# A change to a kernel

A Trainium2 kernel in raw Bass. Each change is traced through the code before it is run; then its result is given, and at the end why.

## The inputs

From the reference program:

~~~python
kernel_name = 'mk_metaformer_d4_conv_nhwc128_r4_5825f9'
~~~

The reference program's inputs, by name, type and shape:

~~~text
x: float32 [32, 16, 16, 32]
L0_conv_w_qkv: float32 [32, 384]
L0_conv_w_out: float32 [128, 32]
L0_conv_b_out: float32 [32]
L0_conv_ln_scale: float32 [32]
L0_ffn_sigma: float32 [16]
L0_ffn_phi: float32 [1024, 16]
L0_ffn_M_u: float32 [4, 3, 32, 32]
L0_ffn_M_phi_plus: float32 [4, 16, 32, 32]
L0_ffn_M_phi_minus: float32 [4, 16, 32, 32]
L0_ffn_log_weights: float32 [4]
L0_ffn_gumbel: float32 [4]
L1_conv_Wa1: float32 [32, 16]
L1_conv_ba1: float32 [16]
L1_conv_Wa2: float32 [32, 16]
L1_conv_ba2: float32 [16]
L1_conv_Wb1: float32 [32, 16]
L1_conv_bb1: float32 [16]
L1_conv_Wb2: float32 [32, 16]
L1_conv_bb2: float32 [16]
L1_conv_ln2_g: float32 [16]
L1_conv_ln2_b: float32 [16]
L1_conv_Wg: float32 [32, 32]
L1_conv_bg: float32 [32]
L1_conv_Wz: float32 [16, 32]
L1_conv_bz: float32 [32]
L1_ffn_W: float32 [32, 32]
L1_ffn_V: float32 [32, 32]
L1_ffn_gamma: float32 [32]
L1_ffn_beta: float32 [32]
L2_conv_W: float32 [9, 32, 32]
L2_ffn_gate_w: float32 [16, 32]
L2_ffn_gate_b: float32 [16]
L2_ffn_weight1: float32 [16, 33, 128]
L2_ffn_weight2: float32 [16, 129, 32]
L3_conv_W: float32 [9, 32, 32]
L3_ffn_W: float32 [32, 32]
L3_ffn_V: float32 [32, 32]
L3_ffn_gamma: float32 [32]
L3_ffn_beta: float32 [32]
~~~

## The kernel

This version passes the check below. Parts that the changes do not touch are left out, as marked.

~~~python
from contextlib import ExitStack
import concourse.bass as bass
from concourse import mybir
F32 = mybir.dt.float32
I32 = mybir.dt.int32
ALU = mybir.AluOpType
ACT = mybir.ActivationFunctionType
AX = mybir.AxisListType.X
P = 128
B, H, W, C = 32, 16, 16, 32
T = H * W
NQ = P // C
G = B // NQ
NT = T // NQ
CH = 4
CW_ = G * T // CH
QH = NT // CH
TC = T // CH
HEADS, DH = 4, 32
KF = 16
FRACS = 4
AR = 3
CT = 16
E, HID, TOPK = 16, 128, 8
TAPS = 9
# ... lines 26 to 31 stand in the diff
ROW_LN = 7
FILT_FROM = 5
ACT_BD = 3
SWEEPS = 11
SETTLED = 2.0 ** -20
CONSTS = [("centre", P), ("mean32", P), ("ones32", P), ("ident", P), ("quarter", P), ("ones", 1), ("par16", 8)]
W_ATTN = [("wv_t", P), ("wo_bd", P), ("wk", NQ * P), ("wq", NQ * P), ("bout", 1), ("lnsc", 1)]
W_STU = [("phi_cols", T), ("sigma", 1), ("lw", FRACS), ("gum", FRACS)]
W_LATE = [("wa", P), ("wb", P), ("wg", P), ("ab_bias", 4 * CT), ("bg", 1), ("wz", 8 * C), ("wz_rows", P), ("g2", 1),
          ("b2", 1), ("bz", 1),
          ("rwt0", P), ("rvt0", P), ("rgam0", 1), ("rbet0", 1), ("band0", 3 * P),
          ("rwt1", P), ("rvt1", P), ("rgam1", 1), ("rbet1", 1), ("band1", 3 * P),
          ("gwc", NQ * E), ("gb", 1), ("w2b", E)]
def width(parts):
    return sum(n for _, n in parts)
def build(nc, force_steps=False, **d):
    x, out = d["x"], d["out"]
    with ExitStack() as ctx:
        def sb(name, shape, dt=F32):
            return ctx.enter_context(nc.sbuf_tensor(name, shape, dt))
        def sem(name):
            return ctx.enter_context(nc.semaphore(name))
        xQ = sb("xQ", [P, G, T])
        xR = sb("xR", [P, NT, B])
# ... lines 56 to 62 stand in the diff
        attn_scratch = sb("attn_scratch", [P, 9216])
        N_FILT, N_RAW, N_TOEP = (AR + T) * C, FRACS * C * C, (T + T // 2 + T // 4 + T // 8) * C
        arena = sb("arena", [P, N_FILT + N_RAW + N_TOEP])
        bank = ctx.enter_context(nc.psum_tensor("bank", [P, 8, CW_], F32))
        def pack(name, parts):
            tile = sb("sb_" + name, [P, width(parts)])
            at, cols = 0, {}
            for part, n in parts:
                cols[part] = tile[:, at:at + n]
                at += n
            return tile, cols
        consts, c_ = pack("consts", CONSTS)
        centre = c_["centre"]
# ... lines 76 to 95 left out
        N_DIFF = (2 * QH - 1) * 4 * C
        diff12, diff32 = (arena[:, n * N_DIFF:(n + 1) * N_DIFF].rearrange("p (t e) -> p t e", e=C) for n in range(2))
        x01 = arena[:, 2 * N_DIFF:2 * N_DIFF + QH * B]
        both = arena[:, 2 * N_DIFF + QH * B:2 * N_DIFF + 2 * QH * B]
# ... lines 100 to 113 left out
        s = {}
        def S(name):
            if name not in s:
                s[name] = sem(name)
            return s[name]
        bankQ = bank[:, :, :].rearrange("p k (g t) -> p (k g) t", t=T)
        def chunkQ(a, j):
            return a[:, 2 * j:2 * j + 2, :]
        def tokens(a, j):
            return a[:, :, TC * j:TC * j + TC]
        def by_batch(a):
            return a.rearrange("p (g t) -> p g t", g=G)
        def flat(a, j):
# ... lines 127 to 139 stand in the diff
            pe.wait_ge(S("ln_squared"), i + 1)
            if i >= 2:
                pe.wait_ge(S("ln_logged"), i - 1)
            pe.matmul(bank[:, var_bank(i), :], mean32, sq[:, i % 2, :], start=True, stop=True)\
                .then_inc(S("ln_var"), 1)
        def ln_pe(pe, k, src, ready):
            ready(0)
            ln_centre(pe, CH * k, src(0))
            for j in range(CH):
                if j + 1 < CH:
                    ready(j + 1)
                    ln_centre(pe, CH * k + j + 1, src(j + 1))
                ln_spread(pe, CH * k + j)
# ... lines 153 to 157 left out
        def ln_rstd(act, i):
# ... lines 159 to 164 left out
            if i >= 2:
                act.wait_ge(S("ln_applied"), i - 1)
# ... lines 167 to 173 left out
        def ln_dve(dve, k, apply=None):
            for j in range(CH):
                i = CH * k + j
                dve.wait_ge(S("ln_rstd"), i + 1)
                if apply is None:
                    dve.tensor_tensor(flat(xn, j), bank[:, j, :], rs[:, i % 2, :], ALU.mult)\
                        .then_inc(S("ln_applied"), 1)
# ... lines 181 to 204 left out
        yb = xR[:, :, :].rearrange("p t b -> p (t b)")
# ... lines 206 to 210 left out
        xm = cut(G * T)
        assert at[0] == XM_END
        xmQ = by_batch(xm)
# ... lines 214 to 226 left out
        yS = cut(G * (T + 1)).rearrange("p (g t) -> p g t", g=G)
        yF = cut(G * (T + 1)).rearrange("p (g t) -> p g t", g=G)
        zs = cut(G * T)
# ... lines 230 to 234 left out
        at[0] = XM_END
        carry = cut(H * 6 * B).rearrange("p (h w b) -> p h w b", h=H, w=6)
        at[0] = 0
        lg = cut(1024).rearrange("p (j t) -> p j t", j=4)
        ex = cut(1024).rearrange("p (j t) -> p j t", j=4)
        pm = cut(1024).rearrange("p (j t) -> p j t", j=4)
        rep = cut(1024).rearrange("p (j t) -> p j t", j=4)
        mo = cut(64)
        xtok = cut(2048).rearrange("p (g h n) -> p g h n", g=G, h=2)
        pmt = cut(1024).rearrange("p (j h n) -> p j h n", j=4, h=2)
        pool_ = cut(E * B).rearrange("p (e b) -> p e b", e=E)
        hid = cut(E * B).rearrange("p (e b) -> p e b", e=E)
        moT = cut(E * B)
# ... lines 248 to 256 stand in the diff
            late = U + 3 - FILT_FROM
            extra = C // 2 - late
            def first(n):
# ... lines 260 to 268 stand in the diff
                engine.wait_ge(S("out_rows"), half + 1)
                gs = slice(G // 2 * half, G // 2 * half + G // 2)
                for q in qs:
                    engine.dma_start(out.rearrange("(g q) h w c -> q (h w) g c", q=NQ)[q]
                                     .rearrange("(r k) g c -> r g k c", k=8)[:, gs],
                                     xN[C * q:C * q + C, gs, :, :]).then_inc(S("stored"), 16)
        @block.sync
        def _(sp):
            for q in range(NQ):
                sp.dma_start(xN[C * q:C * q + C, :, :, :],
                             x.rearrange("(g q) (h v) w c -> q (h v w) g c", q=NQ, v=1)
                             [q].rearrange("(r k) g c -> r g k c", k=8)).then_inc(S("x_in"), 16)
            def load(name, dst, src):
                sp.dma_start(dst, src).then_inc(S(name), 16)
# ... lines 283 to 302 left out
        def _(pool):
            n = [0]
            def link(ins):
                n[0] += 1
                ins.then_inc(S("pool_step"), 1)
                pool.wait_ge(S("pool_step"), n[0])
# ... lines 309 to 319 left out
            link(pool.tensor_scalar(phi_cols[0:32, :], phi_cols[0:32, :], sig4[0:32, :], None, ALU.mult))
            link(pool.tensor_scalar(phi_cols[32:64, 0:T:2], phi_cols[32:64, 0:T:2], sig4[32:64, :], None, ALU.mult))
            link(pool.tensor_scalar(phi_cols[32:64, 1:T:2], phi_cols[32:64, 1:T:2], nsig4[32:64, :], None, ALU.mult))
            pool.sem_inc(S("phi_cols"), 1)
            for u in range(U):
                q_normalise(u)
                if u < FRACS - 1:
                    pool.wait_ge(S("wm_scaled"), u + 2)
                    m = wm_raw[:, u + 1, :]
                    link(pool.tensor_tensor(m, m, wm_raw[:, u, :], ALU.add))
                if u == FRACS - 2:
                    pool.sem_inc(S("wm_seg"), 1)
            pool.wait_ge(S("stu_ps"), CH)
# ... lines 333 to 362 stand in the diff
            link(pool.memset(carry[:, :, 0, :], 0.0))
            link(pool.memset(carry[:, :, 5, :], 0.0))
            pool.sem_inc(S("edges"), 1)
            add_states(0)
            add_rows(0)
            add_rows(1)
            add_states(1)
        @block.tensor
        def _(pe):
            mm = pe.matmul
            def full(ps, lhsT, rhs):
                return mm(ps, lhsT, rhs, start=True, stop=True)
            def keep_busy(n, k, cols=CW_):
                for _ in range(n):
                    full(bank[:, k, 0:cols], ident, consts[:, 0:cols])
            pe.wait_ge(S("wvo_zero"), 1)
            for _ in range(BUSY_START):
                full(bank[:, 4, :], wvo[:, 0, :], wvo[:, :, :])
            pe.wait_ge(S("consts_in"), 16)
            ln_pe(pe, 0, ln_src[0], lambda j: pe.wait_ge(S("xq_in"), j + 1))
# ... lines 383 to 395 left out
            def attn_proj(u):
                j, q = divmod(u, NQ)
                pe.wait_ge(S("ln_applied"), j + 1)
                if u == 0:
                    pe.wait_ge(S("ln_applied"), CH)
# ... lines 401 to 403 left out
                full(bank[:, 5 * (u % 2), :], wk[:, q, :], flat(xn, j)).then_inc(S("k_ps"), 1)
                if u >= 1:
                    pe.wait_ge(S("q_shift"), u)
                full(bank[:, 2, :], wq[:, q, :], flat(xn, j)).then_inc(S("q_ps"), 1)
                if u >= 1:
                    pe.wait_ge(S("v_sb"), u)
                for i in range(4):
                    last = full(bank[:, 4, i * P:(i + 1) * P], xn[:, j * CW_ + i * P:j * CW_ + (i + 1) * P],
# ... lines 412 to 440 left out
                last.then_inc(S("attn_ps"), 1)
            for i in range(U + 3):
                if i < U:
                    attn_proj(i)
                if 0 <= i - 1 < U:
                    attn_mid(i - 1)
                for m in filter_turns(i):
                    filters(m)
                if 0 <= i - 2 < U:
                    attn_ctx(i - 2)
                if 0 <= i - 3 < U:
                    attn_out(i - 3)
            def attention_done(j):
# ... lines 454 to 463 stand in the diff
                return toep[:, SEG_AT[seg] + 4 * m:SEG_AT[seg] + 4 * m + 4, :]
            def onto(k, lo, hi, lhs, cols, at, start=False, stop=False, **kw):
                return mm(bank[:, k, lo * B:hi * B], lhs, cols[:, at * B:(at + hi - lo) * B], start=start, stop=stop, **kw)
# ... lines 467 to 473 stand in the diff
            pe.wait_ge(S("stu_halves"), 3)
            for n, m in enumerate([QH] + [m for m in range(1, 2 * QH) if m != QH]):
                lo, hi = max(0, m - QH), min(QH, m)
                last = onto(3, lo, hi, lag(0, m + QH), x01, lo + QH - m, start=(n == 0), stop=(n == 2 * QH - 2))
            last.then_inc(S("both_ps"), 1)
# ... lines 479 to 485 stand in the diff
                            ln_centre(pe, CH * LN_TRI + j, tokens(xQ, j))
                        if k == bk and m == m_spread:
# ... lines 488 to 494 stand in the diff
            pe.wait_ge(S("x_stu"), CH)
            ln_centre(pe, CH * LN_TRI + CH - 1, tokens(xQ, CH - 1))
            ln_spread(pe, CH * LN_TRI + CH - 1)
            pe.wait_ge(S("w_late_in"), 16)
            pe.wait_ge(S("ln_applied"), 4 * CH)
            for k in range(2):
                for m in range(16):
                    cols = (xnH[:, m, :, :].rearrange("p g w -> p (g w)") if k == 0
                            else xmQ.rearrange("p g (h w) -> p (g h) w", w=W)[:, :, m])
                    last = full(bank[:, 4 * k + m // 4, (m % 4) * P:(m % 4 + 1) * P], cols, [wa, wb][k])
                    if m % 8 == 7:
                        last.then_inc(S("ab_ps"), 1)
            pe.wait_ge(S("a_pre"), 1)
            for j in range(CH):
                last = full(bank[:, j, :], wg, flat(xm, j))
# ... lines 510 to 540 left out
            ln_pe(pe, LN_RNN, ln_src[LN_RNN], lambda k: pe.wait_ge(S("x_tri"), k + 1))
            def wx(i, k, j):
                pe.wait_ge(S("ln_applied"), CH * k + j + 1)
                full(bank[:, j, :], rwt[i], flat([xn, xm][i], j)).then_inc(S("wx_ps"), 1)
            def rnn(i, k):
# ... lines 546 to 557 left out
                        full(bank[:, 4 + j, :], rvt[i], yS[:, 2 * j:2 * j + 2, 0:T])\
                            .then_inc(S(f"sweep_ps{i}"), 1)
                pe.wait_ge(S("settled_rows"), i + 1)
                full(bank[0:1, 0, 0:1], moved[:, CH + 1:CH + 2], ones[:, 0:1]).then_inc(S("settled_sum"), 1)
                pe.wait_ge(S("verdict"), i + 1)
                by_steps = pe.value_load(unsettled[0:1, i:i + 1], min_val=0, max_val=1)
                zt = zs.rearrange("p (g t) -> p g t", g=G)
                with pe.If(by_steps != 0):
                    with pe.Fori(0, T // 2) as t2:
                        for k2 in range(2):
                            mm(bank[:, 6 + k2, 0:G], ident, zt[:, :, bass.ds(t2 * 2 + k2, 1)], start=True, stop=False)
                            pe.wait_ge(S(f"y_step{i}"), t2 * 2 + (k2 + 1))
                            mm(bank[:, 6 + k2, 0:G], rvt[i], yF[:, :, bass.ds(t2 * 2 + k2, 1)],
# ... lines 571 to 583 stand in the diff
                        last = mm(bank[:, 4 + h % 2, 0:P], band[i][:, w, :], carry[:, h - 1, w:w + 4, :],
                                  start=(w == 0), stop=(w == 2))
                    last.then_inc(S("row_ps"), 1)
                    if h >= ROW_LN and (h - ROW_LN) % 4 == 0:
                        centre_next((h - ROW_LN) // 4)
                    elif h > ROW_LN and (h - ROW_LN) % 4 == 1:
                        ln_spread(pe, CH * (k + 1) + (h - ROW_LN) // 4)
                    else:
                        keep_busy(BUSY_ROW, 3, P)
                ln_spread(pe, CH * (k + 1) + 2)
                keep_busy(BUSY[k + 1], 4)
                if i == 1:
                    for j in range(WX_EARLY[1]):
# ... lines 597 to 599 left out
            def experts():
                pe.wait_ge(S("ln_applied"), CH * 7)
# ... lines 602 to 606 left out
                pe.wait_ge(S("ln_applied"), CH * 7)
                for g in range(G):
# ... lines 609 to 631 left out
                for e in range(E):
                    last = full(bank[:, 1, e * B:(e + 1) * B], w1[:, e, :], pool_[0:C + 1, e, :])
                last.then_inc(S("hid_ps"), 1)
                pe.wait_ge(S("hid"), 1)
                for e in range(E):
                    last = full(bank[0:C, 2, e * B:(e + 1) * B], w2[:, e, :], hid[:, e, :])
                last.then_inc(S("eo_ps"), 1)
                keep_busy(BUSY_MOE, 0)
                pe.wait_ge(S("eo_bd"), 1)
                for g in range(G):
# ... lines 642 to 651 left out
        def _(act):
            n = [0]
            def link(ins):
                n[0] += 1
                ins.then_inc(S("act_step"), 1)
                act.wait_ge(S("act_step"), n[0])
# ... lines 658 to 667 left out
            act.activation(nsig4[32:64, :], sig4[32:64, :], ACT.Copy, scale=-1.0).then_inc(S("sig4"), 1)
            act.wait_ge(S("wvo_ps"), 1)
            act.wait_ge(S("wvo_zero"), 1)
            for q in range(NQ):
                rows = slice(C * q, C * q + C)
                last = act.activation(wvo[rows, q, :], bank[rows, 6, 0:P], ACT.Copy, scale=DH ** -0.5 / T)
# ... lines 674 to 683 left out
            def a_v(u):
# ... lines 685 to 687 left out
                act.activation(vo[:, u % 2, :], bank[:, 4, :], ACT.Copy).then_inc(S("v_sb"), 1)
# ... lines 689 to 693 left out
            def a_kn(u):
# ... lines 695 to 697 left out
                act.activation(kN[:, u % 2, :], bank[:, 3, :], ACT.Copy).then_inc(S("k_rows"), 1)
            def a_y(j):
                act.wait_ge(S("attn_ps"), NQ * (j + 1))
                act.activation(flat(yb, j), bank[:, 7, :], ACT.Identity, bias=bout).then_inc(S("attn_y"), 1)
            def a_filters(m):
                act.wait_ge(S("filt_ps"), m + 1)
                act.activation(filt[:, AR:, 2 * m:2 * m + 2].rearrange("p t e -> p e t"),
                               bank[:, 1, :].rearrange("p (e t) -> p e t", e=2), ACT.Copy).then_inc(S("filt_sb"), 1)
            for i in range(U + 3):
                if i in (1, 2):
                    act.wait_ge(S("w_spec_in"), 32)
                    act.wait_ge(S("fw_done"), 1)
                    for n_ in (2 * i - 2, 2 * i - 1):
                        act.activation(wm_raw[:, n_, :], wm_raw[:, n_, :], ACT.Copy, scale=fw[:, 7, n_:n_ + 1])\
                            .then_inc(S("wm_scaled"), 1)
                if i < U:
                    a_k(i)
                if 0 <= i - 1 < U:
                    a_kn(i - 1)
                if i < U:
                    a_v(i)
                    a_q(i)
                for m in filter_turns(i):
                    a_filters(m)
# ... lines 722 to 738 stand in the diff
                ln_square(act, i)
                ln_rstd(act, i)
            def sigmoids():
                act.preload_act_table_set("sigmoid_and_others")
            sigmoids()
            act.wait_ge(S("a_in"), 1)
            act.activation(a_s[:, :], a_in[:, :].rearrange("p (h m) -> p m h", h=16), ACT.Sigmoid).then_inc(S("a_s"), 1)
            act.wait_ge(S("b_in"), 1)
            act.wait_ge(S("b_zero"), 1)
            for par in range(2):
                last = act.activation(b_s[:, par::2, W * par:W * par + W],
                                      b_in[:, :].rearrange("p (h m) -> p m h", h=16)[:, par::2, :], ACT.Sigmoid)
            last.then_inc(S("b_s"), 1)
            act.wait_ge(S("a_s"), 1)
            for g in range(ACT_BD):
                last = act.activation(a_bd[:, :, g, :], a_s.rearrange("p (m i) -> p m i", i=16), ACT.Copy,
# ... lines 755 to 759 left out
            for k in range(2):
                act.wait_ge(S("z_cols"), k + 1)
                act.activation(flat(z_cols, k), bank[:, 4 + k, :], ACT.Copy).then_inc(S("z_cols_sb"), 1)
# ... lines 763 to 768 left out
            act.activation(zT[:, :], bank[:, 6:8, :], ACT.Copy).then_inc(S("z_t"), 1)
            ln_act(act, LN_RNN)
            def rnn(i, k):
# ... lines 772 to 775 left out
                for j in range(CH):
                    act.wait_ge(S("z_in"), CH * i + j + 1)
                    act.activation(yS[:, 2 * j:2 * j + 2, 1:T + 1], flat(zs, j).rearrange("p (g t) -> p g t", g=2),
                                   ACT.Sigmoid, bias=rst[:, 11:12]).then_inc(S(f"sweep_y{i}"), 1)
                for n in range(1, SWEEPS):
                    y = yF if n == SWEEPS - 1 else yS
                    for j in range(CH):
                        act.wait_ge(S(f"sweep_pre{i}"), CH * (n - 1) + j + 1)
                        act.activation(y[:, 2 * j:2 * j + 2, 1:T + 1], pre[:, j, :].rearrange("p (g t) -> p g t", g=2),
                                       ACT.Sigmoid).then_inc(S(f"sweep_y{i}"), 1)
                act.wait_ge(S("verdict"), i + 1)
                by_steps = act.value_load(unsettled[0:1, i:i + 1], min_val=0, max_val=1)
                with act.If(by_steps != 0):
                    act.wait_ge(S(f"x_early{i}"), 1)
                    act.sem_inc(S(f"y_step{i}"), 1)
                    with act.Fori(0, T // 2) as t2:
                        for k2 in range(2):
                            act.wait_ge(S(f"v_step{i}"), t2 * 2 + (k2 + 1))
                            act.activation(yF[:, :, bass.ds(t2 * 2 + (k2 + 1), 1)], bank[:, 6 + k2, 0:G],
                                           ACT.Sigmoid).then_inc(S(f"y_step{i}"), 1)
                    act.wait_ge(S(f"y_step{i}"), T + 1)
# ... lines 797 to 803 stand in the diff
                    last.then_inc(S("back_a"), 1)
                    if j == CH - 1:
                        ln_rstd(act, CH * (k + 1) + j - 1)
                    ln_square(act, CH * (k + 1) + j)
# ... lines 808 to 816 stand in the diff
                act.activation(ex[:, j, :], lg[:, j, :], ACT.Exp, bias=mo[:, j:j + 1], accum_out=mo[:, 4 + j:5 + j])\
                    .then_inc(S("moe_exp"), 1)
            act.wait_ge(S("xtok_ps"), 1)
            act.activation(xtok.rearrange("p g h n -> p (g h n)"), bank[:, 0:4, :].rearrange("p k n -> p (k n)"), ACT.Copy).then_inc(S("xtok"), 1)
            act.preload_act_table_set("gelu_and_others")
            act.wait_ge(S("pmt_ps"), 1)
            act.activation(pmt[:, 0:2].rearrange("p j h n -> p (j h n)"), bank[:, 6, :], ACT.Copy).then_inc(S("pmt"), 1)
# ... lines 824 to 831 stand in the diff
        @block.vector
        def _(dve):
            n = [0]
            def link(ins):
                n[0] += 1
                ins.then_inc(S("dve_step"), 1)
                dve.wait_ge(S("dve_step"), n[0])
            dve.wait_ge(S("x_in"), 16 * NQ)
            for g in range(G):
                last = dve.transpose(xQ[:, g, :].rearrange("p (r k) -> p k r", k=8), xN[:, g, :, :])
                if g % 2:
                    last.then_inc(S("xq_in"), 1)
            ln_dve(dve, 0)
            dve.wait_ge(S("w_stu_in"), 16)
            link(dve.tensor_tensor(fw[:, 0, :], lw, gum, ALU.add))
# ... lines 847 to 857 left out
            dve.tensor_tensor(fw[:, 7, :], fw[:, 6, :], fw[:, 3, :], ALU.add).then_inc(S("fw_done"), 1)
# ... lines 859 to 863 left out
            def v_q(u):
# ... lines 865 to 871 left out
                dve.tensor_tensor(qs[:, u % 2, :], bank[:, 2, :], qb[:, u % 2, :], ALU.add).then_inc(S("q_shift"), 1)
            def v_qw(u):
                dve.wait_ge(S("q_exp"), u + 1)
                link(dve.tensor_reduce(out=qz[:, u % 2, :], in_=qe[:, u % 2, :].rearrange("p (k r) -> p k r", r=32),
                                       axis=AX, op=ALU.add, apply_transpose=True))
# ... lines 877 to 882 left out
            def v_ctx(u):
# ... lines 884 to 889 left out
                for h in range(HEADS):
                    rows = slice(C * h, C * h + C)
                    last = dve.tensor_tensor(cwt[rows, u % 3, :, :], heads[rows, :, h, :], rz[rows], ALU.mult)
                last.then_inc(S("ctx_sb"), 1)
            for i in range(U + 2):
                if i < U:
                    v_k(i)
                    v_q(i)
                if 0 <= i - 1 < U:
                    v_qw(i - 1)
                if 0 <= i - 2 < U:
                    v_ctx(i - 2)
            def attn_apply(j, i):
                dve.tensor_tensor(flat(xn, j), bank[:, j, :], rs[:, i % 2, :], ALU.mult).then_inc(S("ln_applied"), 1)
                dve.wait_ge(S("ln_applied"), i + 1)
# ... lines 905 to 924 stand in the diff
            def add_stu(j):
                dve.wait_ge(S("stu_ps"), j + 1)
# ... lines 927 to 933 stand in the diff
            def twice(j, i):
                h4 = xnH[:, 4 * j:4 * j + 4, :, :].rearrange("p h g w -> p g h w")
                for out_ in (tokens(xmQ, j).rearrange("p g (h w) -> p g h w", w=W), h4):
                    last = dve.tensor_tensor(out_, bank[:, j, :].rearrange("p (g h w) -> p g h w", g=G, w=W),
                                             rs[:, i % 2, :].rearrange("p (g h w) -> p g h w", g=G, w=W), ALU.mult)
                last.then_inc(S("ln_applied"), 1)
            def normalise(j):
                dve.wait_ge(S("ln_rstd"), CH * LN_TRI + j + 1)
                twice(j, CH * LN_TRI + j)
            add_stu(0)
            add_stu(1)
            normalise(0)
            normalise(1)
# ... lines 947 to 951 left out
            for k in range(2):
# ... lines 953 to 955 left out
                for half in range(2):
                    dve.wait_ge(S("ab_ps"), 2 * k + half + 1)
                    first = 4 * k + 2 * half
                    last = dve.tensor_tensor(pre4[:, 32 * half:32 * half + 32, :],
                                             bank[:, first:first + 2, :].rearrange("p k (m n) -> p (k m) n", n=2 * CT),
                                             ab_bias[:, k:k + 1, :].to_broadcast([P, 32, 2 * CT]), ALU.add)
# ... lines 962 to 973 left out
            link(dve.tensor_reduce(out=zst[:, 0, :], in_=zp, axis=AX, op=ALU.add))
            link(dve.tensor_scalar(zst[:, 0, :], zst[:, 0, :], -1.0 / CT, None, ALU.mult))
            zm = zst[:, 0, :].rearrange("p (q j o) -> p q j o", q=NQ, o=1).to_broadcast([P, NQ, 16, CT])
            dve.tensor_tensor(z4[0], zp, zm, ALU.add).then_inc(S("z_c"), 1)
            dve.wait_ge(S("bz_ps"), 1)
            dve.tensor_tensor(bz2[:, :], bank[:, 6, 0:1], bz, ALU.add).then_inc(S("bz2"), 1)
            dve.tensor_scalar(wz[:, :, :], wz[:, :, :], g2, None, ALU.mult).then_inc(S("wz_g"), 1)
            dve.wait_ge(S("z_sq"), 1)
            dve.tensor_reduce(out=zst[:, 1, :], in_=z4[1], axis=AX, op=ALU.add).then_inc(S("z_var"), 1)
# ... lines 983 to 989 left out
            def add_triangle(k):
                dve.wait_ge(S("tri_ps"), k + 1)
                up, ga, xc = (grid_cols(a, k) for a in (upd, gate, xQf))
                link(dve.scalar_tensor_tensor(out=up, in0=bank[:, k, :].rearrange("p (j n) -> p n j", j=4),
                                              scalar=bz2[:, :], in1=ga, op0=ALU.add, op1=ALU.mult))
                dve.tensor_tensor(xc, xc, up, ALU.add).then_inc(S("x_tri"), 1)
            def normalise_cols(k):
                n = CH * LN_RNN + k
                dve.wait_ge(S("ln_rstd"), n + 1)
                dve.tensor_tensor(flat(xn, k), bank[:, k, :], rs[:, n % 2, :], ALU.mult).then_inc(S("ln_applied"), 1)
# ... lines 1000 to 1003 left out
            def rnn(i, k):
                dve.wait_ge(S(["x_tri", "back_v"][i]), [CH, 2 * CH][i])
                dve.memset(yS[:, :, 0:1], 0.0)
                dve.memset(yF[:, :, 0:1], 0.0)
# ... lines 1008 to 1017 left out
                dve.tensor_tensor(rst[:, 2:3], rst[:, 3:4], mv[:, 1:2], ALU.add).then_inc(S("bn_var_in"), 1)
# ... lines 1019 to 1024 left out
                for j in range(CH):
                    if i == 0:
                        wx_cols = bank[:, 0:4, G * H * j:G * H * (j + 1)].rearrange("p k (n w) -> p n k w", w=4)
                        z_cols = flat(zs, j).rearrange("p (n k w) -> p n k w", k=4, w=4)
                    else:
                        wx_cols = bank[:, 0:4, 2 * TC * j:2 * TC * (j + 1)].rearrange("p k (g t) -> p g k t", g=2)
                        z_cols = flat(zs, j).rearrange("p (g k t) -> p g k t", g=2, k=4)
                    dve.tensor_scalar(z_cols, wx_cols, rst[:, 7:8], rst[:, 9:10], ALU.mult, ALU.add)\
                        .then_inc(S("z_in"), 1)
                dve.wait_ge(S("z_in"), CH * (i + 1))
                for n in range(1, SWEEPS):
                    for j in range(CH):
                        dve.wait_ge(S(f"sweep_ps{i}"), CH * (n - 1) + j + 1)
                        dve.tensor_tensor(pre[:, j, :], bank[:, 4 + j, :], flat(zs, j), ALU.add)\
                            .then_inc(S(f"sweep_pre{i}"), 1)
                for j in range(CH):
                    dve.wait_ge(S(f"sweep_y{i}"), CH * (SWEEPS - 1) + j + 1)
                    link(dve.tensor_tensor(pre[:, j, :].rearrange("p (g t) -> p g t", g=2),
                                           yF[:, 2 * j:2 * j + 2, 1:T + 1], yS[:, 2 * j:2 * j + 2, 1:T + 1], ALU.subtract))
                    link(dve.tensor_reduce(out=moved[:, j:j + 1], in_=pre[:, j, :], axis=AX, op=ALU.max,
                                           apply_absolute_value=True))
                link(dve.tensor_reduce(out=moved[:, CH:CH + 1], in_=moved[:, 0:CH], axis=AX, op=ALU.max))
                dve.tensor_scalar(moved[:, CH + 1:CH + 2], moved[:, CH:CH + 1], -1.0 if force_steps else SETTLED, None,
                                  ALU.is_le).then_inc(S("settled_rows"), 1)
                dve.wait_ge(S("settled_sum"), i + 1)
# ... lines 1050 to 1062 stand in the diff
                                last = dve.tensor_copy(*back(j, q, r))
                    if qs[-1] == NQ - 1:
                        last.then_inc(S("back_v"), 1)
                def normalise(j):
                    n = CH * (k + 1) + j
                    dve.wait_ge(S("ln_rstd"), n + 1)
                    dve.tensor_tensor([tokens(xmQ, j), by_batch(flat(xm, j))][i], by_batch(bank[:, j, :]),
                                      by_batch(rs[:, n % 2, :]), ALU.mult)\
                        .then_inc(S("ln_applied"), 1)
                for h in range(1, H):
# ... lines 1073 to 1079 stand in the diff
                    if h in (6, 10, 14):
                        back_half(h // 4 - 1, (2, 3))
                    if h in (9, 13):
                        normalise(h // 4 - 2)
                back_half(3, (0, 1, 2, 3))
                normalise(2)
                normalise(3)
            def experts():
                dve.wait_ge(S("gate_l"), 1)
                link(dve.tensor_scalar(lg.rearrange("p j t -> p (j t)"), bank[:, 4:6, :].rearrange("p k n -> p (k n)"), gb, None, ALU.add))
                for j in range(4):
                    dve.tensor_reduce(out=mo[:, j:j + 1], in_=lg[:, j, :], axis=AX, op=ALU.max, negate=True)\
                        .then_inc(S("moe_max"), 1)
                for j in range(4):
# ... lines 1094 to 1105 left out
                pp = bank[:, 0, :].rearrange("p (g m) -> p g m", g=G)
                for q in range(NQ):
                    last = dve.tensor_copy(pool_[0:C, :, q:B:NQ].rearrange("p e g -> p g e"),
                                           pp[C * q:C * q + C, :, E * q:E * q + E])
                last.then_inc(S("pooled"), 1)
                dve.wait_ge(S("eo_ps"), 1)
                link(dve.tensor_tensor(moT[0:C, :].rearrange("p (b e) -> p b e", e=E),
                                       bank[0:C, 2, :].rearrange("p (e b) -> p b e", e=E),
                                       w2b.rearrange("p (o e) -> p o e", o=1).to_broadcast([C, B, E]), ALU.add))
                for gg in range(2):
                    for qp in range(2):
                        m4 = moT[0:C, :].rearrange("p (j n r) -> p j n r", j=4, r=32)[:, :, 2 * gg + qp, :]
                        last = dve.transpose(moB[64 * gg + 32 * qp:64 * gg + 32 * qp + 32, :, :], m4)
                link(last)
# ... lines 1120 to 1129 stand in the diff
            scan(1, 7)
            rnn(1, 8)
            dve.wait_ge(S("x_rnn1"), 1)
            dve.wait_ge(S("xq_in"), CH)
            for g in range(G):
                last = dve.transpose(xN[:, g, :, :], xnQ[:, g, :].rearrange("p (r k) -> p k r", k=8))
                if g % (G // 2) == G // 2 - 1:
                    last.then_inc(S("out_rows"), 1)
def lay_out(x, **w):
    import numpy as np
    w = {k: np.asarray(v) for k, v in w.items()}
    f = np.float32
    def blocks(m, n=NQ):
# ... lines 1143 to 1152 left out
    def rows(v, n=P):
# ... lines 1154 to 1158 left out
    def gather(parts, table):
        for name, n in parts:
            assert table[name].shape == (P, n), (name, table[name].shape)
        return np.ascontiguousarray(np.concatenate([table[n] for n, _ in parts], axis=1))
# ... lines 1163 to 1181 left out
    stu = {"phi_cols": phi, "sigma": sigma, "lw": rows(w["L0_ffn_log_weights"]), "gum": rows(w["L0_ffn_gumbel"])}
    t = {k[len("L1_conv_"):]: v for k, v in w.items() if k.startswith("L1_conv_")}
    late = {"wa": blocks(np.concatenate([t["Wa1"], t["Wa2"]], axis=1)),
            "wb": blocks(np.concatenate([t["Wb1"], t["Wb2"]], axis=1)), "wg": blocks(t["Wg"]),
            "ab_bias": rows(np.concatenate([t["ba1"], t["ba2"], t["bb1"], t["bb2"]])), "bg": column(t["bg"]),
# ... lines 1187 to 1204 left out
def kernel(**inputs):
# ... lines 1206 to 1214 left out
    args["out"] = nc.dram_tensor("out_0", (B, H, W, C), _mybir.dt.float32, kind="ExternalOutput").ap()
# ... lines 1216 to 1218 left out
~~~

## The check

Each version is built for the chip and then run in the instruction-level simulator with its race detector on. The run must end, and the outputs must be finite and agree with the reference within bounds. A version can fail by a data race, a semaphore race, a deadlock, NaN or inf, wrong values, a read of memory that it has not written, or a refusal by the build. The simulator fills memory that was never written with NaN and refuses most reads of bytes that still belong to an earlier tile.

## Change 1, to the kernel above

~~~diff
--- before.py
+++ after.py
@@ -26,6 +26,7 @@
 LN_CONV, LN_TOK = 1e-6, 1e-5
 BUSY = {2: 6, 3: 2, 4: 1, 5: 3, 6: 1, 7: 5, 8: 0}
 BUSY_ROW = 1
+BUSY_TO_R = 3
 BUSY_START = 3
 BUSY_MOE = 2
 WX_EARLY = [0, 2]
@@ -56,7 +57,7 @@
         xN = xR[:, :, :].rearrange("p (g k) c -> p g k c", g=G)
         xn = sb("xn", [P, G * T])
         xnQ = xn[:, :].rearrange("p (g t) -> p g t", g=G)
-        xnH = xR[:, :, :].rearrange("p t b -> p (t b)").rearrange("p (h g w) -> p h g w", h=H, g=G)
+        xnH = xn[:, :].rearrange("p (h g w) -> p h g w", h=H, g=G)
         sq = sb("sq", [P, 2, CW_])
         lnv = sb("lnv", [P, 2, CW_])
         rs = sb("rs", [P, 2, CW_])
@@ -127,13 +128,16 @@
             return a[:, j * CW_:(j + 1) * CW_]
         xQf = xQ[:, :, :].rearrange("p g t -> p (g t)")
         xRf = xR[:, :, :].rearrange("p t b -> p (t b)")
+        x2f, x2 = xRf, xRf.rearrange("p (g t) -> p g t", g=G)
+        n2f, n2 = xQf, xQf.rearrange("p (t b) -> p t b", b=B)
         LN_TRI = 3
         LN_RNN = 4
+        LN_SCAN1 = 7
         def grid_cols(a, k):
             return a.rearrange("p (n j) -> p n j", j=W)[:, :, 4 * k:4 * k + 4]
         LN_EPS = [LN_CONV, LN_TOK, LN_TOK, LN_CONV, LN_TOK, LN_CONV, LN_TOK, LN_CONV, LN_TOK]
         def var_bank(i):
-            return (4 if i // CH == LN_TRI else 6) + i % 2
+            return (4 if i // CH in (LN_TRI, LN_SCAN1) else 6) + i % 2
         def ln_centre(pe, i, src):
             pe.matmul(bank[:, i % CH, :], centre, src, start=True, stop=True).then_inc(S("ln_centred"), 1)
         def ln_spread(pe, i):
@@ -248,9 +252,9 @@
         moB = cut(4 * C).rearrange("p (j o) -> p j o", o=C)
         assert at[0] + 1024 <= XM_END - G * T
         moD = cut(4 * 256).rearrange("p (j m o) -> p j m o", j=4, m=8)
-        ln_src = [lambda j: chunkQ(xQ, j), lambda j: flat(yb, j), lambda j: flat(xRf, j),
-                  lambda j: tokens(xQ, j), lambda j: grid_cols(xQf, j), lambda j: flat(xRf, j),
-                  lambda j: tokens(xQ, j), lambda j: flat(xRf, j), lambda j: tokens(xQ, j)]
+        ln_src = [lambda j: chunkQ(xQ, j), lambda j: flat(yb, j), lambda j: chunkQ(xQ, j),
+                  lambda j: tokens(xQ, j), lambda j: grid_cols(xQf, j), lambda j: chunkQ(x2, j),
+                  lambda j: tokens(x2, j), lambda j: chunkQ(x2, j), lambda j: tokens(x2, j)]
         ACT_PHASES = [(0, 2)] * (CH - 1) + [(0,)]
         ACT_TO_R = [(q, 0) for q in range(NQ)] + [(0, 2), (2, 2)]
         def filter_turns(i):
@@ -260,9 +264,14 @@
                 return n + max(0, n - (late - extra))
             n = i - FILT_FROM
             return range(first(n), first(n + 1)) if n >= 0 else range(0)
+        def stu_tokens(j, q, r):
+            return xQ[C * q:C * q + C, :, TC * j + r:TC * j + TC:NQ]
+        def to_r(k, q, r):
+            dst = xR if k == 2 else n2
+            return dst[C * r:C * r + C, :, q:B:NQ].rearrange("p t g -> p g t"), xnQ[C * q:C * q + C, :, r:T:NQ]
         def back(j, q, r):
-            return (xQ[C * q:C * q + C, :, TC * j + r:TC * j + TC:NQ],
-                    xR[C * r:C * r + C, NT // CH * j:NT // CH * (j + 1), q:B:NQ].rearrange("p t g -> p g t"))
+            return (xnQ[C * q:C * q + C, :, TC * j + r:TC * j + TC:NQ].rearrange("p g (h w) -> p g h w", h=4),
+                    carry[C * r:C * r + C, 4 * j:4 * j + 4, 1:5, q:B:NQ].rearrange("p h w g -> p g h w"))
         loads = []
         def store(engine, qs):
             for half in range(2):
@@ -333,30 +342,26 @@
             for par in range(2):
                 link(pool.memset(b_s[:, par::2, W * (1 - par):W * (1 - par) + W], 0.0))
             pool.sem_inc(S("b_zero"), 1)
-            xr4 = xR[:, :, :].rearrange("p (h w) b -> p h w b", w=4)
             def add_rows(i):
                 for j in range(CH):
-                    pool.wait_ge(S("row_done"), H * i + 4 * j + 4)
-                    rows = xr4[:, 4 * j:4 * j + 4]
-                    link(pool.tensor_tensor(rows, rows, carry[:, 4 * j:4 * j + 4, 1:5, :], ALU.add))
+                    pool.wait_ge(S("back_v"), CH * i + j + 1)
+                    pool.wait_ge(S("back_a"), CH * i + j + 1)
+                    link(pool.tensor_tensor(tokens(x2, j), tokens(x2, j), tokens(xnQ, j), ALU.add))
                     pool.sem_inc(S("back_sum"), 1)
             def add_states(i):
+                src, dst = [(xQ, x2), (x2, xnQ)][i]
                 def add(j):
-                    link(pool.tensor_tensor(chunkQ(xnQ, j), chunkQ(xQ, j), yF[:, 2 * j:2 * j + 2, 1:T + 1], ALU.add))
-                if i == 1:
-                    pool.wait_ge(S("back_v"), 2 * CH)
-                    pool.wait_ge(S("back_a"), 2 * CH)
+                    return pool.tensor_tensor(chunkQ(dst, j), chunkQ(src, j), yF[:, 2 * j:2 * j + 2, 1:T + 1], ALU.add)
                 for j in range(CH):
                     pool.wait_ge(S(f"sweep_y{i}"), CH * (SWEEPS - 1) + j + 1)
-                    add(j)
+                    link(add(j))
                 pool.sem_inc(S(f"x_early{i}"), 1)
                 pool.wait_ge(S("verdict"), i + 1)
                 by_steps = pool.value_load(unsettled[0:1, i:i + 1], min_val=0, max_val=1)
                 with pool.If(by_steps != 0):
                     pool.wait_ge(S("y_final"), i + 1)
                     for j in range(CH):
-                        pool.tensor_tensor(chunkQ(xnQ, j), chunkQ(xQ, j), yF[:, 2 * j:2 * j + 2, 1:T + 1], ALU.add)\
-                            .then_inc(S(f"x_again{i}"), 1)
+                        add(j).then_inc(S(f"x_again{i}"), 1)
                         pool.wait_ge(S(f"x_again{i}"), j + 1)
                 pool.sem_inc(S(f"x_rnn{i}"), 1)
             pool.wait_ge(S("x_tri"), CH)
@@ -454,10 +459,10 @@
                 pe.wait_ge(S("filt_sb"), C // 2)
                 pe.wait_ge(S("attn_y"), [1, 2, CH, CH][j])
             ln_pe(pe, 1, ln_src[1], attention_done)
+            ln_pe(pe, 2, ln_src[2], lambda j: pe.wait_ge(S("x_attn"), j + 1))
             keep_busy(BUSY[2], 4)
             pe.wait_ge(S("xr_v"), 1)
             pe.wait_ge(S("xr_a"), 1)
-            ln_pe(pe, 2, ln_src[2], lambda j: None)
             pe.wait_ge(S("toep_in"), 16 * FRACS * NQ)
             pe.wait_ge(S("ln_applied"), 3 * CH)
             def lag(seg, m):
@@ -467,7 +472,7 @@
             for seg, lo, hi in ((3, 0, 8), (2, 8, 16), (1, 16, 32)):
                 for m in range(hi):
                     t0 = max(lo, m)
-                    last = onto(4 + lo // 16, t0 % 16, t0 % 16 + hi - t0, lag(seg, m), xn, t0 - m,
+                    last = onto(4 + lo // 16, t0 % 16, t0 % 16 + hi - t0, lag(seg, m), xRf, t0 - m,
                                 start=(m == 0 and seg != 2), stop=(m == hi - 1), skip_group_check=(seg >= 2))
                 if hi % 16 == 0:
                     last.then_inc(S("stu_ps"), 1)
@@ -479,7 +484,7 @@
             for k, first, diff in ((6, 2 * QH, diff12), (7, 3 * QH, diff32)):
                 for m in range(first - QH):
                     lo = max(0, m + 2 * QH - first)
-                    onto(k, lo, QH, lag(0, m), xn, first + lo - m, start=(m == 0))
+                    onto(k, lo, QH, lag(0, m), xRf, first + lo - m, start=(m == 0))
                     for j, bk, m_centre, m_spread in ((0, 6, 4, 8), (1, 7, 2, 6), (2, 7, 14, 18)):
                         if k == bk and m == m_centre:
                             pe.wait_ge(S("x_stu"), j + 1)
@@ -488,7 +493,7 @@
                             ln_spread(pe, CH * LN_TRI + j)
                 for m in range(1, 2 * QH):
                     lo, hi = max(0, m - QH), min(QH, m)
-                    onto(k, lo, hi, diff[:, 4 * (m - 1):4 * m, :], xn, (QH if k == 6 else 0) + lo + QH - m)
+                    onto(k, lo, hi, diff[:, 4 * (m - 1):4 * m, :], xRf, (QH if k == 6 else 0) + lo + QH - m)
                 pe.wait_ge(S("both_sb"), 1)
                 mm(bank[:, k, :], ident, both, start=False, stop=True).then_inc(S("stu_ps"), 1)
             keep_busy(BUSY[3], 6)
@@ -571,13 +576,12 @@
                                start=False, stop=True).then_inc(S(f"v_step{i}"), 1)
             def scan(i, k):
                 keep_busy(BUSY[k], [5, 0][i])
-                pe.wait_ge(S("xr_v"), 2 + i)
-                pe.wait_ge(S("xr_a"), 2 + i)
-                ln_pe(pe, k, ln_src[k], lambda j: None)
+                ln_pe(pe, k, ln_src[k], lambda j: pe.wait_ge(S(["x_rnn0", "x_moe"][i]), [1, j + 1][i]))
+                pe.wait_ge(S("ln_applied"), CH * k + 1)
+                keep_busy(BUSY_TO_R, 0)
                 def centre_next(j):
-                    pe.wait_ge(S("back_v"), CH * i + j + 1)
-                    pe.wait_ge(S("back_a"), CH * i + j + 1)
-                    ln_centre(pe, CH * (k + 1) + j, tokens(xQ, j))
+                    pe.wait_ge(S("back_sum"), CH * i + j + 1)
+                    ln_centre(pe, CH * (k + 1) + j, tokens(x2, j))
                 for h in range(1, H):
                     pe.wait_ge(S("row_done"), H * i + h)
                     for w in range(3):
@@ -722,17 +726,13 @@
                 if i >= 3 and (i - 3) % NQ == NQ - 1:
                     a_y((i - 3) // NQ)
             ln_act(act, 1)
-            def to_layout_r(k, dep, v):
-                act.wait_ge(S(dep), v)
-                for q in range(NQ):
-                    for r in range(NQ):
-                        if (q, r) in ACT_TO_R:
-                            last = act.activation(
-                                xR[C * r:C * r + C, :, q:B:NQ].rearrange("p t g -> p g t"),
-                                (by_batch(xn) if dep == "x_rnn0" else xQ)[C * q:C * q + C, :, r:T:NQ], ACT.Copy)
+            def to_layout_r(k):
+                act.wait_ge(S("ln_applied"), CH * (k + 1))
+                for q, r in ACT_TO_R:
+                    last = act.activation(*to_r(k, q, r), ACT.Copy)
                 last.then_inc(S("xr_a"), 1)
-            to_layout_r(0, "x_attn", CH)
             ln_act(act, 2)
+            to_layout_r(2)
             act.wait_ge(S("both_ps"), 1)
             act.activation(both, bank[:, 3, :], ACT.Copy).then_inc(S("both_sb"), 1)
             for i in range(CH * LN_TRI, CH * LN_TRI + CH):
@@ -797,7 +797,7 @@
                 act.sem_inc(S("y_final"), 1)
             def scan_back(i, k):
                 for j in range(CH):
-                    act.wait_ge(S("back_sum"), CH * i + j + 1)
+                    act.wait_ge(S("row_done"), H * i + 4 * j + 4)
                     for q in range(NQ):
                         for r in ACT_PHASES[j]:
                             last = act.activation(*back(j, q, r), ACT.Copy)
@@ -808,9 +808,9 @@
                     if j != CH - 2:
                         ln_rstd(act, CH * (k + 1) + j)
             rnn(0, 4)
-            to_layout_r(1, "x_rnn0", 1)
             lnexp()
             ln_act(act, 5)
+            to_layout_r(5)
             scan_back(0, 5)
             for j in range(4):
                 act.wait_ge(S("moe_max"), j + 1)
@@ -824,8 +824,8 @@
             act.wait_ge(S("hid_ps"), 1)
             act.activation(hid.rearrange("p e b -> p (e b)"), bank[:, 1, :], ACT.Gelu).then_inc(S("hid"), 1)
             lnexp()
-            to_layout_r(2, "x_moe", CH)
             ln_act(act, 7)
+            to_layout_r(7)
             scan_back(1, 7)
             rnn(1, 8)
             store(act, (2, 3))
@@ -905,20 +905,19 @@
                 dve.scalar_tensor_tensor(out=flat(xQf, j), in0=flat(xn, j), scalar=lnsc,
                                          in1=flat(xQf, j), op0=ALU.mult, op1=ALU.add).then_inc(S("x_attn"), 1)
             ln_dve(dve, 1, attn_apply)
-            def to_layout_r(dep, v):
-                dve.wait_ge(S(dep), v)
+            def to_layout_r(k):
+                dve.wait_ge(S("ln_applied"), CH * (k + 1))
                 for q in range(NQ):
                     for r in range(NQ):
                         if (q, r) not in ACT_TO_R:
-                            last = dve.tensor_copy(
-                                xR[C * r:C * r + C, :, q:B:NQ].rearrange("p t g -> p g t"),
-                                (by_batch(xn) if dep == "x_rnn0" else xQ)[C * q:C * q + C, :, r:T:NQ])
+                            last = dve.tensor_copy(*to_r(k, q, r))
                 last.then_inc(S("xr_v"), 1)
-            to_layout_r("x_attn", CH)
             ln_dve(dve, 2)
+            to_layout_r(2)
             dve.wait_ge(S("xr_a"), 1)
             dve.wait_ge(S("toep_in"), 16 * FRACS * NQ)
-            dve.tensor_tensor(x01, xn[:, 0:QH * B], xn[:, QH * B:2 * QH * B], ALU.add).then_inc(S("stu_halves"), 1)
+            dve.wait_ge(S("xr_v"), 1)
+            dve.tensor_tensor(x01, xRf[:, 0:QH * B], xRf[:, QH * B:2 * QH * B], ALU.add).then_inc(S("stu_halves"), 1)
             a1, a2, a3 = (toep[:, 4 * m:4 * (m + 2 * QH - 1), :] for m in (1, 1 + QH, 1 + 2 * QH))
             dve.tensor_tensor(diff12, a1, a2, ALU.subtract).then_inc(S("stu_halves"), 1)
             dve.tensor_tensor(diff32, a3, a2, ALU.subtract).then_inc(S("stu_halves"), 1)
@@ -927,7 +926,7 @@
                 stu = bank[:, 4 + j, :].rearrange("p (t b) -> p t b", b=B)
                 for q in range(NQ):
                     for r in range(NQ):
-                        xs, _ = back(j, q, r)
+                        xs = stu_tokens(j, q, r)
                         last = dve.tensor_tensor(xs, stu[C * r:C * r + C, :, q:B:NQ].rearrange("p t g -> p g t"), xs,
                                                  ALU.add)
                 last.then_inc(S("x_stu"), 1)
@@ -1050,13 +1049,14 @@
                 dve.tensor_scalar(unsettled[0:1, i:i + 1], bank[0:1, 0, 0:1], P - 0.5, None, ALU.is_lt)\
                     .then_inc(S("verdict"), 1)
             def scan(i, k):
-                to_layout_r(["x_rnn0", "x_moe"][i], [1, CH][i])
                 ln_dve(dve, k)
+                to_layout_r(k)
                 dve.wait_ge(S("edges"), 1)
-                dve.wait_ge(S("ln_applied"), CH * (k + 1))
-                dve.tensor_copy(carry[:, 0, 1:5, :], xn[:, 0:P].rearrange("p (w b) -> p w b", b=B)).then_inc(S("row_done"), 1)
+                dve.wait_ge(S("xr_v"), 2 + i)
+                dve.wait_ge(S("xr_a"), 2 + i)
+                dve.tensor_copy(carry[:, 0, 1:5, :], n2f[:, 0:P].rearrange("p (w b) -> p w b", b=B)).then_inc(S("row_done"), 1)
                 def back_half(j, qs):
-                    dve.wait_ge(S("back_sum"), CH * i + j + 1)
+                    dve.wait_ge(S("row_done"), H * i + 4 * j + 4)
                     for q in qs:
                         for r in range(NQ):
                             if r not in ACT_PHASES[j]:
@@ -1073,7 +1073,7 @@
                     dve.wait_ge(S("row_ps"), (H - 1) * i + h)
                     dve.scalar_tensor_tensor(out=carry[:, h, 1:5, :],
                                              in0=bank[:, 4 + h % 2, 0:P].rearrange("p (w b) -> p w b", b=B), scalar=0.0,
-                                             in1=xn[:, h * P:(h + 1) * P].rearrange("p (w b) -> p w b", b=B),
+                                             in1=n2f[:, h * P:(h + 1) * P].rearrange("p (w b) -> p w b", b=B),
                                              op0=ALU.max, op1=ALU.add).then_inc(S("row_done"), 1)
                     if h in (5, 9, 13):
                         back_half(h // 4 - 1, (0, 1))
@@ -1120,10 +1120,10 @@
                 for m in range(8):
                     last = dve.tensor_scalar(moD[:, :, m, :], moB[:, :, :], par16[:, m:m + 1], None, ALU.mult)
                 last.then_inc(S("eo_bd"), 1)
-                dve.wait_ge(S("back_a"), CH)
+                dve.wait_ge(S("back_sum"), CH)
                 for j in range(CH):
                     dve.wait_ge(S("moe_ps"), j + 1)
-                    dve.tensor_tensor(flat(xQf, j), flat(xQf, j), bank[:, 4 + j, :], ALU.add).then_inc(S("x_moe"), 1)
+                    dve.tensor_tensor(flat(x2f, j), flat(x2f, j), bank[:, 4 + j, :], ALU.add).then_inc(S("x_moe"), 1)
             rnn(0, 4)
             scan(0, 5)
             experts()
~~~

### Trace

1. Hunks in order.
 - `BUSY_TO_R = 3`: a filler count.
 - `xnH`: moves from `xR` to `xn`.
 - Aliases `x2f, x2` on `xR` and `n2f, n2` on `xQ`. `var_bank` uses banks 4/5 for `LN_SCAN1` (k=7) too.
 - `ln_src` 2, 5, 6, 7, 8: now Q layout, on `xQ` or `x2`.
 - `stu_tokens`, `to_r`, `back`: `back` now goes from `carry` to `xnQ`.
 - Pool `add_rows` and `add_states`: `x2 += xnQ`; `xQ`->`x2`, then `x2`->`xnQ`.
 - PE: `ln_pe(2)` earlier, STU operands `xRf`, scan waits, filler on bank 0.
 - ACT: `to_layout_r` after each LN; `scan_back` waits `row_done`.
 - DVE: `to_layout_r` after the LN, `x01` from `xRf`, rows from `n2f`, MoE sum into `x2f`.

2. Shapes. `B=32, T=256, G=8, NQ=4, NT=64, CW_=512, TC=64`. In `to_r`, dst `[32, 64, 8]` turned to `[32, 8, 64]`, src `xnQ[C*q.., :, r:T:NQ]` is `[32, 8, 64]`. `n2` is `xQf` as (t b) with b=32, so t=64, equal to `xR`. In `back`, dst is `[32,8,16]` split to `[32,8,4,4]`; src `carry[.., 4j:4j+4, 1:5, q:B:NQ]` is `[32,4,4,8]` turned to `[32,8,4,4]`. Token 64j+16h+4w+r matches row 4j+h, column 4w+r. Start partitions are multiples of 32 and all operands are SBUF, so the copies are legal for ACT and DVE.

3. LN 2 in its new place. PE runs `ln_pe(pe, 2, ..., x_attn >= j+1)` right after `ln_pe(1)`. Centre i=8 writes bank 0, last read by `attn_apply(0, 4)`. That read precedes `x_attn`=1 because DVE waits `ln_applied` before issuing the sum. `flat(xQf, j)` covers columns 512j..512j+511, the same as `chunkQ(xQ, j)`. Does LN 2's write of `flat(xn, j)` overrun the read in `x_attn`'s instruction? It waits `ln_rstd` 9+j, which descends from `x_attn` j+1: closed. `keep_busy(BUSY[2], 4)` touches bank 4 while k=2 variance uses 6/7: no conflict.

4. First `to_layout_r(2)`. ACT and DVE wait `ln_applied >= 12`, then write `xR`. Old contents are `yb`, read by LN 1's centres, long complete by that count. PE waits `xr_v`, `xr_a >= 1` before the Toeplitz products on `xRf`. DVE waits `xr_a`, and the added `dve.wait_ge(S("xr_v"), 1)`, before `x01`; the own-engine wait is needed, since the Trainium skill's VectorE page says the drain does not make a same-engine read-after-write safe. ACT does `to_layout_r(2)` before `both_ps`; PE produces `both_ps` only after `xr_a`: no cycle.

5. `xnH` in `xn`. `twice` writes it during LN 3. Earlier readers are the `to_layout_r(2)` copies: DVE has waited for both `xr_v` and `xr_a`, and the STU no longer reads `xn`. The new `xn` readers are PE's `xnH[:, m, :, :]` matmuls behind `ln_applied >= 16`. The next shown write is `normalise_cols`, whose `ln_rstd` comes from `ln_pe(LN_RNN)`, issued later on PE; the Trainium skill states that matmuls complete in program order. Lines 214 to 226, which may place `upd` and `gate`, are left out; nothing printed puts them on `xn`.

6. RNN 0. Pool writes `x2` from `xQ` and `yF`. Readers of `xR` before were the STU matmuls, far upstream of `sweep_y0`. The conditional redo uses `add(j)` with `x_again` waits, then `x_rnn0` is incremented. LN 5 centres wait `x_rnn0 >= 1` for every j, so both variants of `x2` are complete. PE's `wx` reads of `xn` precede LN 5's write of `xn`.

7. `n2` overwrites `xQ` at k=5. Is `xQ` still the source for Pool's sum? `to_layout_r(5)` waits `ln_applied >= 24`, downstream of `x_rnn0`: closed. At k=7 the old readers of `xQ` are DVE's own rows of scan 0, finished before `ln_applied` 32. Counts: `xr_a` and `xr_v` reach 1, 2, 3 for k=2, 5, 7, matching `2 + i`. Row 0 waits both, plus `edges`.

8. Filler. `pe.wait_ge(S("ln_applied"), CH * k + 1)` is met after DVE read bank 0 for j=0, and ACT's square of bank 0 came earlier still. Three products into bank 0 conflict with nothing, as DVE is then on banks 1 to 3. `centre_next(0)` rewrites bank 0 on the same engine.

9. Scan loop, i=0. Row counts: one copy plus 15 rows is 16 = H. DVE at h=5 and 6 does `back_half(0, ...)` with `row_done >= 4` already met; `back_v`=1 after row 6. ACT j=0 waits `row_done` 4, writes its phases, `back_a`=1. Pool then sums and raises `back_sum`=1. PE at h=7 issues the row's matmuls with `row_ps` first, then `centre_next(0)` waits `back_sum` 1. Could DVE be blocked there? Row 7 needs only `row_ps` 7, already issued. PE at h=8 spreads; ACT has squared; `normalise(0)` on DVE at h=9 gets `ln_rstd`.
 Middle trip: `back_v`=2 at h=10, centre 1 at h=11, spread at h=12, `normalise(1)` at h=13. Last: `back_half(2)` ends at h=14, centre 2 at h=15; ACT j=3 waits row 16, copies, then `ln_rstd` for j=2, whose spread follows PE's loop. No cycle appears. The fourth centre is in left-out lines; the call helper carries its wait.

10. `back` writes `xn` while rows run. Rows take `n2f`, not `xn`; the last readers of `xn` are the `to_layout_r` copies, both behind row 0's `xr` waits, and ACT's `row_done` wait inherits them. `add_rows` waits both `back_v` and `back_a` at 4i+j+1, so all of `tokens(xnQ, j)` is written. `x2` was last read by LN 5 on PE, upstream.

11. MoE. `dve.wait_ge(S("back_sum"), CH)` orders Pool's sums before `flat(x2f, j) += bank[4+j]`. LN 7 waits `x_moe >= j+1` on the same columns. Its variance banks: `ln_spread(28)` to bank 4 runs after `x_moe >= 2`, and `ln_spread(29)` to bank 5 after `x_moe >= 3`, while DVE reads 6 or 7. Banks 6/7 would have met unread MoE output; 4/5 do not. Rows later reuse 4/5 after the logs were taken. LN 7's write of `xn` follows `back_sum` 4, so Pool's reads of `xnQ` are done.

12. End. `rnn(1)` begins with `back_v >= 8`, which no longer covers ACT's reads of `carry`. Does a memset of `yS` race with them? DVE's `normalise(3)` earlier waited an `ln_rstd` descending from centre 3, hence `back_sum` 8 and `back_a` 8: closed. `add_states(1)` drops its waits on `back_v`/`back_a`, but Pool itself waited them at 8 in `add_rows(1)`, and its `link` waits order `x2`. `xN` overlays `x2`: the final transposes wait `x_rnn1`, after Pool's last read of `x2`.

13. Weighing. No printed path shows an unordered access, a missing writer or a cycle. The riskiest new access is `back` writing `xnQ` while the scan runs; it is closed by row 0's waits on `xr_v` and `xr_a`. The remaining uncertainty is in left-out aliases of `xn` and `xR` in the triangle part. The forecast is a pass.

Verdict before the run: it passes the check (chance of passing: 83 in 100).

### Result

The version passed the check.

## Why change 1 passed

A near version failed with a data race:

~~~text
RaceCondition: Single-core race (core 0)
READ(xR) without proper synchronization with prior op WRITE(xR) which is DVE instruction #230, but this READ is only synchronized with DVE instructions through #229.
Prior Instruction I-3431 : DVE TensorCopy wait:S[ln_applied]>=12 out=[dt.float32@xR_set+65536:[[2048, 32], [4, 8], [32, 64]]] in=[dt.float32@xn_set+1:[[2048, 32], [4, 512]]] 
Current Instruction I-3443 : DVE TensorTensor wait:S[toep_in]>=256 out=[dt.float32@arena_set+7936:[[27744, 128], [1, 512]]] in=[dt.float32@xR_set:[[2048, 128], [1, 512]], dt.float32@xR_set+512:[[2048, 128], [1, 512]]] op=AluOpType.add  update:S[stu_halves]++1
~~~

From that version to this one:

~~~diff
--- before.py
+++ after.py
@@ -578,5 +578,6 @@
                 keep_busy(BUSY[k], [5, 0][i])
                 ln_pe(pe, k, ln_src[k], lambda j: pe.wait_ge(S(["x_rnn0", "x_moe"][i]), [1, j + 1][i]))
-                keep_busy(BUSY_TO_R, 3)
+                pe.wait_ge(S("ln_applied"), CH * k + 1)
+                keep_busy(BUSY_TO_R, 0)
                 def centre_next(j):
                     pe.wait_ge(S("back_sum"), CH * i + j + 1)
@@ -916,4 +917,5 @@
             dve.wait_ge(S("xr_a"), 1)
             dve.wait_ge(S("toep_in"), 16 * FRACS * NQ)
+            dve.wait_ge(S("xr_v"), 1)
             dve.tensor_tensor(x01, xRf[:, 0:QH * B], xRf[:, QH * B:2 * QH * B], ALU.add).then_inc(S("stu_halves"), 1)
             a1, a2, a3 = (toep[:, 4 * m:4 * (m + 2 * QH - 1), :] for m in (1, 1 + QH, 1 + 2 * QH))
@@ -1051,5 +1053,6 @@
                 to_layout_r(k)
                 dve.wait_ge(S("edges"), 1)
-                dve.wait_ge(S("ln_applied"), CH * (k + 1))
+                dve.wait_ge(S("xr_v"), 2 + i)
+                dve.wait_ge(S("xr_a"), 2 + i)
                 dve.tensor_copy(carry[:, 0, 1:5, :], n2f[:, 0:P].rearrange("p (w b) -> p w b", b=B)).then_inc(S("row_done"), 1)
                 def back_half(j, qs):
~~~

The easiest place to break is the read behind `x01`. After the change, DVE itself writes `xR` in `to_layout_r(2)` (10 of the 16 copies; ACT does the 6 in `ACT_TO_R`) and then reads `xRf[:, 0:QH * B]` and the next 512 columns. Waiting on `xr_a` covers only ACT's copies. The added `dve.wait_ge(S("xr_v"), 1)` covers DVE's own, since `last.then_inc(S("xr_v"), 1)` sits on the tenth.

The near version lacked that wait. Its message names I-3443, the add with `update:S[stu_halves]`, reading `xR` across 128 partitions, against I-3431, DVE instruction #230. That copy starts 65536/2048 = 32 partitions into `xR` and reads from `xn_set+1`: the pair (0, 1), DVE's first copy. Synchronization reached only #229, so none of the ten copies was covered.

The deciding rule is on the VectorE page of the Trainium skill: the drain does not make a same-engine read-after-write safe. The message enforces it. The page's measurements show the immediately preceding write read stale, and one intervening operation removing it, so they do not show #230 read stale on a chip. By the page's model of held instructions, this add, whose inputs start in another quadrant than the input of the last copy (3, 3), starts only when the copies have finished; this is not run.

The trace in hindsight. Step 4 decided it: it names the `xr_v` wait, the missing own-engine order and the VectorE rule, which is the near version's failure. The ranking in step 13 put `back` first instead; its closing waits are as printed.

Step 6 is false in "Readers of `xR` before were the STU matmuls": DVE's `x01` add also reads `xRf`. It too is upstream, since the `lag(0, m + QH), x01` products feed `both_ps`. Step 12 is false in "no longer covers ACT's reads of `carry`": before the change Pool's `add_rows`, not ACT, read `carry` for the sum, and ACT's reads are new; the closing argument there is unaffected.

Steps 9 and 12 lean on the left-out fourth centre of each scan; step 5 on unprinted placements, which step 13 admits. The pass settles these doubts for the simulator only.

To carry over. When a change makes an engine read a buffer that its own earlier copies now fill, check for a wait on a semaphore raised by the last of those copies; on VectorE, program order and a wait on the other engine's share do not cover them.
